# A change to a kernel

A Trainium2 kernel in raw Bass. Each change is traced through the code before it is run; then its result is given, and at the end why.

## The inputs

From the reference program:

~~~python
kernel_name = 'mk_gnn_resnorm_d1_gnn_r32_53ad30'
_drawn_inputs = setup_inputs
def setup_inputs(seed: int=0):
    np.random.seed(seed)
    _w = jnp.asarray
    def _rec_inputs():
        import jax
        import jax.numpy as jnp
        _gk = jax.random.key(seed)
        x = -0.0005121 + 1.001 * jax.random.normal(jax.random.fold_in(_gk, 1), (3125, 64), jnp.float32)
        _s = jax.random.randint(jax.random.fold_in(_gk, 2), (25000,), 0, 3125, jnp.int32)
        _d = jax.random.randint(jax.random.fold_in(_gk, 3), (25000,), 0, 3125, jnp.int32)
        _loop = jnp.arange(3125, dtype=jnp.int32)
        src = jnp.concatenate([_s, _d, _loop])
        dst = jnp.concatenate([_d, _s, _loop])
        _o = jnp.argsort(dst, stable=True)
        src = src[_o]
        dst = dst[_o]
        edge_weight1 = 0.000614103 + 0.999867 * jax.random.normal(jax.random.fold_in(_gk, 12), (53125, 1), jnp.float32)
        return (x, src, dst, edge_weight1)
    x, src, dst, edge_weight1 = _rec_inputs()
    def _L0_gnn_setup():
        import jax, jax.numpy as jnp
        import numpy as np
        N_NODES = 50000
        N_EDGES = 25000
        IN_C, HID_C, OUT_C = (64, 128, 64)
        def _mp_layer(x, src, dst, edge_attr, W, b):
            n = x.shape[0]
            loops = jnp.arange(n, dtype=src.dtype)
            src2 = jnp.concatenate([src, loops])
            dst2 = jnp.concatenate([dst, loops])
            ea2 = jnp.concatenate([edge_attr, jnp.zeros((n, edge_attr.shape[1]), dtype=edge_attr.dtype)], axis=0)
            x_i = x[dst2]
            x_j = x[src2]
            msg = jnp.concatenate([x_i, x_j, ea2], axis=1) @ W + b
            agg = jax.ops.segment_sum(msg, dst2, num_segments=n)
            return jax.nn.relu(agg)
        key = jax.random.key(seed)
        k = jax.random.split(key, 8)
        x = jax.random.normal(k[0], (N_NODES, IN_C), dtype=jnp.float32)
        edge_index = jax.random.randint(k[1], (2, N_EDGES), 0, N_NODES, dtype=jnp.int64)
        edge_attr = jax.random.normal(k[2], (N_EDGES, 1), dtype=jnp.float32)
        s1 = 1.0 / np.sqrt(2 * IN_C + 1)
        s2 = 1.0 / np.sqrt(2 * HID_C + 1)
        W1 = jax.random.uniform(k[3], (2 * IN_C + 1, HID_C), jnp.float32, -s1, s1)
        b1 = jax.random.uniform(k[4], (HID_C,), jnp.float32, -s1, s1)
        W2 = jax.random.uniform(k[5], (2 * HID_C + 1, OUT_C), jnp.float32, -s2, s2)
        b2 = jax.random.uniform(k[6], (OUT_C,), jnp.float32, -s2, s2)
        return {'x': x, 'edge_index': edge_index, 'edge_attr': edge_attr, 'W1': W1, 'b1': b1, 'W2': W2, 'b2': b2}
    _L0_gnn_all = _L0_gnn_setup()
    _L0_gnn_in = {k: v for k, v in _L0_gnn_all.items() if k in ('W1', 'b1', 'W2', 'b2')}
    del _L0_gnn_all
    return {'x': x, 'src': src, 'dst': dst, 'edge_weight1': edge_weight1, 'L0_gnn_W1': _L0_gnn_in['W1'], 'L0_gnn_b1': _L0_gnn_in['b1'], 'L0_gnn_W2': _L0_gnn_in['W2'], 'L0_gnn_b2': _L0_gnn_in['b2']}
def setup_inputs(seed=0):
    import zlib
    import numpy as np
    out = dict(_drawn_inputs(seed))
    spreads = {}
    factors = {}
    for name, (base, spread) in spreads.items():
        noise = np.random.default_rng([zlib.crc32(name.encode()), seed]).standard_normal(out[name].shape)
        drawn = base * np.exp(spread * noise) if base else spread * noise
        out[name] = jnp.asarray(drawn.astype(out[name].dtype))
    for name, factor in factors.items():
        out[name] = (out[name] * factor).astype(out[name].dtype)
    return out
~~~

## The kernel

This version passes the check below. Parts that the changes do not touch are left out, as marked.

~~~python
import concourse.bass as bass
from concourse import mybir
from contextlib import ExitStack
FP32 = mybir.dt.float32
BF16 = mybir.dt.bfloat16
I32 = mybir.dt.int32
FP16 = mybir.dt.float16
ALU = mybir.AluOpType
ACT = mybir.ActivationFunctionType
AX = mybir.AxisListType
N = 3125
C = 64
HID = 128
Q = 125
G = N // Q
EPS = 1e-5
SLOTS = 128
LOOPS = 5
WD = 5
K = N // WD
J = K // Q
PW = 3 * C
XC = C + 1
XW = 3 * XC
WINDOWS = G * G
SET = 8
NSETS = -(-WINDOWS // SET)
EP = 3
EPILOGUES = tuple((a, min(a + EP, G)) for a in range(0, G, EP))
LEAD = 4
KEY_BLOCK = {1: 7, 2: 22, 3: 38, 4: 48}
SUM_SET = {0: 10, 1: 17, 2: 29, 3: 45, 4: 54}
TURN = (18, 25, 32, 41, 50, 60, 69, 78, 82)
def set_size(k):
    return min(SET, WINDOWS - k * SET)
def last_set(g):
    return (g * G + G - 1) // SET
def turn_block(i):
    return TURN[i]
def last_set_block(g):
    return (g * G + G - 1) // SET
XA = 12
KB = 12
VROWS = EP * KB
VFROM = 128 - VROWS
VHALF = 64
ROUND = 12582912.0
LIFT = 64.0
CODE = 128.0
MID = N // 2
BATCHES = ((0, 6), (6, 12), (12, 16), (16, 19), (19, 22), (22, 25))
def gnn(nc, x, x_tiles, dst, edges, edge_attr, W1, b1, W2, b2, out, E):
    EC = E // Q
    BG = max(b - a for a, b in BATCHES)
    with ExitStack() as ctx:
        def sb(name, shape, dt):
            return ctx.enter_context(nc.sbuf_tensor(name, shape, dt))
        def pb(name, shape, dt):
            return ctx.enter_context(nc.psum_tensor(name, shape, dt))
        def sem(name):
            return ctx.enter_context(nc.semaphore(name))
        se_dram = nc.dram_tensor("se_scratch", [N], FP32, kind="Internal").ap()
# ... lines 63 to 68 left out
        iota2 = sb("iota2", [128, SLOTS, 2], BF16)
        thr_neg = sb("thr_neg", [Q, J], FP32)
        x_nat = sb("x_nat", [Q, G, C], FP32)
        base = sb("base", [Q, G, C], FP32)
        se = sb("se", [Q, G], FP32)
        se_rest = sb("se_rest", [Q, G, 2], FP32)
        stats_flat = sb("stats", [Q, VFROM + G * KB], BF16)
        stats = stats_flat[:, VFROM:VFROM + G * KB].rearrange("p (g k) -> p g k", g=G)
        adj = sb("adj", [128, G * G * Q + 1], BF16)
        adj4 = adj[:, 0:G * G * Q].rearrange("p (g h e) -> p g h e", g=G, h=G)
        still = adj[:, 4 * G * Q:4 * G * Q + 512]
        assert 4 * G >= (LEAD + 3) * SET
        free = [G * G * Q]
        def tail(shape, dt):
            n = 1
            for s in shape[1:]:
                n *= s
            n *= 2 if dt in (FP32, I32) else 1
            free[0] -= n + n % 2
            ap = adj[0:shape[0], free[0] - free[0] % 2:free[0] - free[0] % 2 + n]
            free[0] -= free[0] % 2
            if dt is not BF16:
                ap = ap.bitcast(dt)
            if len(shape) == 3:
                ap = ap.rearrange("p (a b) -> p a b", a=shape[1])
            return ap
        se_w = tail([Q, J, WD], FP32)
        se_junk = tail([Q, J * WD, SLOTS], BF16)
        attrs = tail([Q, J, SLOTS], FP32)
        d_f = tail([Q, J, SLOTS], FP32)
        off_idx = tail([Q, J], I32)
        sums_group = free[0] // (G * Q)
        pairs = tail([Q, J, 2 * SLOTS], I32)
        q_f = tail([Q, J, SLOTS], FP32)
        lo_f = tail([Q, J, SLOTS], FP32)
        hi_f = tail([Q, J, SLOTS], FP32)
        m_f = tail([Q, J, SLOTS], FP32)
        key_f = tail([Q, J, SLOTS], FP32)
        assert free[0] // (G * Q) > 5 * (J - 2) + 2
        x_rest = tail([Q, G, C], FP32)
        dst_rows = tail([Q, EC + 2], I32)
        rows16 = tail([Q, EC + 1], FP16)
        edge_of = tail([Q, J, 2], FP32)
        block_of = tail([Q, J], FP32)
        row16 = tail([Q, J, EC + 1], FP16)
        iota5 = tail([Q, Q], FP16)
        thr_mid = tail([Q, J], FP32)
        past = tail([Q, J, Q], FP16)
        pick = tail([Q, J, Q], FP16)
        brows = tail([128, HID], FP32)
        brest = tail([128, 2, HID], FP32)
        bpart = tail([128, 3, HID], BF16)
        junk = tail([Q, J, EC], BF16)
        cnt2 = tail([Q, J], FP32)
        assert free[0] // (G * Q) > 5 and sums_group > 5 * (J - 1) + 2
        keys = sb("keys", [128, WINDOWS, 2], BF16)
        keyl, keyr = keys[:, :, 0], keys[:, :, 1]
        oh = [sb(f"oh{s}", [128, SET, Q, 2], BF16) for s in range(3)]
        x3_flat = sb("x3", [Q, G * XW + 1], BF16)
        x3 = x3_flat[:, 0:G * XW].rearrange("p (g c) -> p g c", g=G)
        z3 = sb("z3", [Q, G, PW], BF16)
        u = [sb(f"u{s}", [Q, EP, 2 * C + 1], FP32) for s in range(2)]
        vt = sb("vt", [128, Q], BF16)
        turn = sb("turn", [128, EP * Q], FP32)
        turn_last = oh[1][:, :, :, :].rearrange("p a b c -> p (a b c)").bitcast(FP32)
        def flat(i):
            return turn_last if i == len(EPILOGUES) - 1 else turn[:, :]
        used = [0]
        def late(shape):
            n = 2
            for d in shape[1:]:
                n *= d
            ap = x3_flat[:, used[0]:used[0] + n].bitcast(FP32)
            used[0] += n
            if len(shape) == 3:
                ap = ap.rearrange("p (a b) -> p a b", a=shape[1])
            return ap
# ... lines 146 to 162 left out
        acc = [pb(f"acc{s}", [128, 512], FP32) for s in range(2)]
        epb = pb("epb", [128, 2, 512], FP32)
        def z_cols(n):
            return epb[0:Q, 0, 0:n * 2 * C].rearrange("p (m c) -> p m c", c=2 * C)
        def bank2(g):
            s = g % 6
            return pset[s // 2][:, s % 2, 0:PW] if s < 4 else acc[5 - s][:, 0:PW]
        MW = C + 2
        BANK_GROUPS = 512 // MW
        NBANK = -(-G // BANK_GROUPS)
        gz_dram = nc.dram_tensor("gz_scratch", [N, C], FP32, kind="Internal").ap()
# ... lines 174 to 176 left out
        free[0] = G * G * Q
# ... lines 178 to 215 left out
        xnat_in = [sem("xnat_in0"), sem("xnat_in1")]
# ... lines 217 to 231 left out
        dist_ready = sem("dist_ready")
        keyt_done = sem("keyt_done")
# ... lines 234 to 241 left out
        sech = sem("se_chain")
        se_parts = sem("se_parts")
        se_ready = sem("se_ready")
        dch = sem("dve_chain")
        oh_ready = sem("oh_ready")
        built = sem("built")
        evac = sem("evac")
        loops_ready = sem("loops_ready")
        zeros_ready = sem("zeros_ready")
        hi_ready = sem("hi_ready")
        rest_ready = sem("rest_ready")
        mid_ready = sem("mid_ready")
        acc_done = sem("acc_done")
        acc_read = sem("acc_read")
        u_ready = sem("u_ready")
        t_ready = sem("t_ready")
        ut_ready = sem("ut_ready")
        h_ready = sem("h_ready")
        ht_ready = sem("ht_ready")
        zp_ready = sem("zp_ready")
        z3_ready = sem("z3_ready")
# ... lines 263 to 269 left out
        def _(gp):
# ... lines 271 to 290 left out
            gp.iota(pairs[:, :, 2 * (SLOTS - LOOPS):2 * SLOTS].rearrange("p j (e t) -> p j e t", t=2),
                    [[Q * WD, J], [1, WD], [0, 2]], base=0, channel_multiplier=WD).then_inc(loops_ready, 1)
            gp.memset(vt[:, :], 0.0).then_inc(zeros_ready, 1)
            gp.memset(bw[:, :, :], 0.0).then_inc(zeros_ready, 1)
            gp.memset(stats_flat[:, 0:VFROM], 0.0).then_inc(zeros_ready, 1)
            gp.memset(x3[:, :, C:XC], 1.0).then_inc(consts, 1)
            gp.memset(x3[:, :, XC + C:2 * XC], 0.0).then_inc(consts, 1)
            gp.memset(x3[:, :, 2 * XC + C:3 * XC], 0.0).then_inc(consts, 1)
            def gather_edges(j):
                gp.wait_ge(off_ready, j + 1)
                gp.indirect_dma_start(pairs[:, j, 0:2 * (SLOTS - LOOPS)], None, edges,
                                      bass.IndirectOffsetOnAxis(off_idx[:, j:j + 1], 0)).then_inc(pairs_in[j], 16)
            def gather_attrs(j):
                gp.indirect_dma_start(attrs[:, j, 0:SLOTS - LOOPS], None, edge_attr,
                                      bass.IndirectOffsetOnAxis(off_idx[:, j:j + 1], 0)).then_inc(attrs_in[j], 16)
# ... lines 306 to 313 left out
            def split_sums(j):
# ... lines 315 to 318 left out
                gp.wait_ge(se_in[j], 16)
                gp.tensor_copy(s0, v.unsqueeze(2).broadcast_to(wide)).then_inc(sech, 1)
                gp.wait_ge(sech, 4 * j + 1)
                gp.tensor_tensor(r[:, :, 0], v, s0[:, :, 0], ALU.subtract).then_inc(sech, 1)
                gp.wait_ge(sech, 4 * j + 2)
                gp.tensor_copy(s1, r[:, :, 0:1].broadcast_to(wide)).then_inc(sech, 1)
                gp.wait_ge(sech, 4 * j + 3)
                gp.tensor_tensor(r[:, :, 1], r[:, :, 0], s1[:, :, 0], ALU.subtract).then_inc(sech, 1)
                gp.wait_ge(sech, 4 * j + 4)
                gp.tensor_copy(s2, r[:, :, 1:2].broadcast_to(wide)).then_inc(se_parts, 1)
            for j in range(J):
                split_sums(j)
            gp.wait_ge(flag_ready, 1)
            missed = gp.value_load(flag[0:1, 0:1], min_val=0, max_val=1)
            with gp.If(missed):
                gp.wait_ge(o_out[0], 16 * ((len(BATCHES) + 1) // 2))
                gp.wait_ge(o_out[1], 16 * (len(BATCHES) // 2))
                gp.memset(g_free[:, 0:1], 0.0).then_inc(g_sems["base_ready"], 1)
                gp.memset(g_free[:, 1:2], 0.0).then_inc(g_sems["z_stored"], 16)
# ... lines 338 to 358 left out
        def _(dve):
            chain = [0]
            def link(ins):
                chain[0] += 1
                ins.then_inc(dch, 1)
                dve.wait_ge(dch, chain[0])
            dve.memset(still, 0.0).then_inc(still_ready, 1)
            dve.wait_ge(dst_in, 16)
            dve.wait_ge(pick_consts, 2)
            dve.tensor_tensor(edge_of, dst_rows[:, 0:2].unsqueeze(1).broadcast_to([Q, J, 2]),
                              block_of.unsqueeze(2).broadcast_to([Q, J, 2]), ALU.subtract).then_inc(pickch, 1)
            dve.wait_ge(pickch, 1)
            def pick_row(j):
                dve.tensor_scalar(past[:, j, :], iota5, edge_of[:, j, 1:2], None, ALU.is_gt).then_inc(pickch, 1)
                dve.wait_ge(pickch, j + 2)
                dve.scalar_tensor_tensor(out=pick[:, j, :], in0=iota5, scalar=edge_of[:, j, 0:1],
                                         in1=past[:, j, :], op0=ALU.is_gt, op1=ALU.subtract).then_inc(pick_ready, 1)
            def row_bank(j):
                return pset[j // 2][0:Q, j % 2, :] if j < 4 else epb[0:Q, 0, :]
            def offset(j):
                if j == 0:
                    dve.wait_ge(rows_done, 1)
                    row = row_bank(0)
                else:
                    dve.wait_ge(rows_copied, j)
                    row = row16[:, j, :]
                link(dve.tensor_scalar(junk[:, j, :], row[:, 0:EC], thr_mid[:, j:j + 1], None, ALU.is_lt, ALU.add,
                                       accum_out=cnt2[:, j:j + 1]))
                dve.scalar_tensor_tensor(out=off_idx[:, j:j + 1], in0=row[:, EC:EC + 1], scalar=float(EC),
                                         in1=cnt2[:, j:j + 1], op0=ALU.mult, op1=ALU.add).then_inc(off_ready, 1)
            pick_row(0)
            pick_row(1)
# ... lines 391 to 396 left out
            def key_distances(j):
                dve.wait_ge(pairs_in[j], 16)
                dve.wait_ge(loops_ready, 2)
                dve.tensor_scalar(d_f[:, j, :], pairs[:, j, 1::2], thr_neg[:, j:j + 1], None, ALU.add)
                link(dve.tensor_scalar(q_f[:, j, :], pairs[:, j, 0::2], -float(Q // 2), 1.0 / Q, ALU.add, ALU.mult))
            def key_tiles(j):
                link(dve.tensor_scalar(hi_f[:, j, :], q_f[:, j, :], ROUND, LIFT - ROUND, ALU.add, ALU.add))
            def key_sums(j):
                link(dve.scalar_tensor_tensor(out=m_f[:, j, :], in0=d_f[:, j, :], scalar=1.0 / WD, in1=hi_f[:, j, :],
                                              op0=ALU.mult, op1=ALU.add))
                dve.tensor_tensor(lo_f[:, j, :], q_f[:, j, :], hi_f[:, j, :], ALU.subtract)
                dve.scalar_tensor_tensor(out=key_f[:, j, :], in0=d_f[:, j, :], scalar=float(WD - 1), in1=m_f[:, j, :],
                                         op0=ALU.is_le, op1=ALU.mult).then_inc(key_ready, 1)
            def attr_sums(j, r0, r1):
                dve.wait_ge(attrs_in[j], 16)
                for r in range(r0, r1):
                    dve.scalar_tensor_tensor(out=se_junk[:, j * WD + r, :], in0=d_f[:, j, :], scalar=float(r),
                                             in1=attrs[:, j, :], op0=ALU.is_equal, op1=ALU.mult,
                                             accum_out=se_w[:, j, r:r + 1]).then_inc(se_ready, 1)
            def onehots(k):
                n = set_size(k)
                if k >= 3:
                    dve.wait_ge(built, k - 2)
                dve.tensor_tensor(
                    out=oh[k % 3][:, 0:n, :, :],
                    in0=iota2[:, 0:Q, :].unsqueeze(1).broadcast_to([128, n, Q, 2]),
                    in1=keys[:, k * SET:k * SET + n, :].unsqueeze(2).broadcast_to([128, n, Q, 2]),
                    op=ALU.is_equal).then_inc(oh_ready, 1)
            def rest_of_x(i, a, b):
                dve.wait_ge(xs_ready, i + 1)
                dve.tensor_tensor(x_rest[:, a:b, :], x_nat[:, a:b, :], x3[:, a:b, 0:C], ALU.subtract).then_inc(xs_rest, 1)
            def low_of_x(i, a, b):
                dve.wait_ge(xm_ready, i + 1)
                dve.tensor_tensor(x3[:, a:b, 2 * XC:2 * XC + C], x_rest[:, a:b, :], x3[:, a:b, XC:XC + C], ALU.subtract)\
                   .then_inc(xl_ready, 1)
            def bias_rest(k):
                before = brows[VHALF:128, :] if k == 0 else brest[VHALF:128, k - 1, :]
                dve.wait_ge(bp_ready, k + 1)
                dve.tensor_tensor(brest[VHALF:128, k, :], before, bpart[VHALF:128, k, :], ALU.subtract).then_inc(br_ready, 1)
            def reduce_sums(g):
                i, m = divmod(g, EP)
                dve.wait_ge(acc_done, g + 1)
                if i >= 2 and m == 0:
                    dve.wait_ge(t_ready, i - 1)
                dve.tensor_reduce(u[i % 2][:, m, C:2 * C + 1], acc[g % 2][0:Q, 0:XW].rearrange("p (t c) -> p c t", t=3), AX.X, ALU.add)\
                   .then_inc(acc_read, 1)
            def z_rest(i):
                a, b = EPILOGUES[i]
                n = b - a
                dve.wait_ge(hi_ready, i + 1)
                dve.tensor_tensor(u[i % 2][:, 0:n, 0:C], z_cols(n)[:, :, 0:C], z3[:, a:b, 0:C], ALU.subtract)\
                   .then_inc(rest_ready, 1)
            def z_low(i):
                a, b = EPILOGUES[i]
                dve.wait_ge(mid_ready, i + 1)
                dve.tensor_tensor(z3[:, a:b, 2 * C:3 * C], u[i % 2][:, 0:b - a, 0:C], z3[:, a:b, C:2 * C], ALU.subtract)\
                   .then_inc(z3_ready, 1)
            rest_of_x(0, 0, XA)
            key_distances(0)
# ... lines 456 to 468 left out
            for k in range(5, NSETS):
# ... lines 470 to 477 left out
                for j in range(1, J):
                    if k == KEY_BLOCK[j] + 2:
                        dve.wait_ge(dist_ready, j)
                        key_tiles(j)
                    if k == KEY_BLOCK[j] + 3:
# ... lines 483 to 485 left out
                        attr_sums(j, k - SUM_SET[j], k - SUM_SET[j] + 1)
                for g in range(G):
                    if k == last_set_block(g) + 6:
                        reduce_sums(g)
                for i in range(len(EPILOGUES)):
                    if k == turn_block(i) + 9:
                        z_rest(i)
                    if k == turn_block(i) + 14:
                        z_low(i)
            last = len(EPILOGUES) - 1
            reduce_sums(G - 2)
            z_low(last - 2)
            fc = [0]
            def fpost(ins):
                fc[0] += 1
                ins.then_inc(fch, 1)
            def flink(ins):
                fpost(ins)
                dve.wait_ge(fch, fc[0])
            def base_of(a, b):
                def over(t):
                    return t.unsqueeze(2).broadcast_to([Q, b - a, C])
                def along(k):
                    return b2w2[:, k:k + 1, :].broadcast_to([Q, b - a, C])
                late_part = f_t[:, 0:b - a, :]
                dve.tensor_tensor(base[:, a:b, :], base[:, a:b, :], along(0), ALU.add)
                flink(dve.tensor_tensor(late_part, over(se[:, a:b]), along(1), ALU.mult))
                flink(dve.tensor_tensor(base[:, a:b, :], base[:, a:b, :], over(stats[:, a:b, 0]), ALU.mult))
                flink(dve.tensor_tensor(base[:, a:b, :], base[:, a:b, :], late_part, ALU.add))
            reduce_sums(G - 1)
            dve.wait_ge(b2_in, 16 * 2)
            for j in range(J):
                dve.wait_ge(se_in[j], 16)
            base_of(0, BATCHES[1][1])
            base_of(BATCHES[1][1], BATCHES[2][1])
            z_rest(last - 1)
            z_low(last - 1)
            z_rest(last)
            z_low(last)
            dve.tensor_reduce(deg_sum[:, :], stats[:, :, 0], AX.X, ALU.add).then_inc(deg_ready, 1)
            na = 0
            for i, (a, b) in enumerate(BATCHES):
# ... lines 528 to 579 left out
            with dve.If(missed):
                dve.wait_ge(o_out[0], 16 * ((len(BATCHES) + 1) // 2))
                dve.wait_ge(o_out[1], 16 * (len(BATCHES) // 2))
                chain = [0]
                def link(ins):
                    chain[0] += 1
                    ins.then_inc(g_sems["fin"], 1)
                    dve.wait_ge(g_sems["fin"], chain[0])
                dve.wait_ge(g_sems["consts"], 3)
                dve.wait_ge(g_sems["loaded"], 16 * 6)
                for layer in range(2):
# ... lines 591 to 603 left out
                    if layer == 0:
                        with dve.Fori(0, G) as g:
                            dve.wait_ge(g_sems["base_ready"], g + 1)
                            dve.tensor_scalar(g_v[:, 0:1], g_sum[:, bass.ds(g, 1), C + 1], 1.0, None, ALU.add)\
                               .then_inc(g_sems["u_ready"], 1)
                            dve.tensor_copy(g_v[:, 1:2], g_sum[:, bass.ds(g, 1), C])
                            dve.tensor_tensor(g_u[:, C:2 * C].unsqueeze(1), g_sum[:, bass.ds(g, 1), 0:C],
                                              x_nat[:, bass.ds(g, 1), :], ALU.add)
                            dve.wait_ge(g_sems["u_ready"], 2 * g + 1)
                            dve.tensor_scalar(g_u[:, 0:C].unsqueeze(1), x_nat[:, bass.ds(g, 1), :], g_v[:, 0:1], None, ALU.mult)\
                               .then_inc(g_sems["u_ready"], 1)
                            dve.wait_ge(g_sems["zs_ready"], g + 1)
                            dve.scalar_tensor_tensor(out=g_t1, in0=epb[0:Q, 0, C:2 * C], scalar=g_v[:, 0:1],
                                                     in1=g_zs[:, 0:C], op0=ALU.mult, op1=ALU.add).then_inc(g_sems["t1_ready"], 1)
                dve.wait_ge(g_sems["base_ready"], G + 1)
                bc = lambda t: t[:, :].unsqueeze(2).broadcast_to([Q, G, C])
# ... lines 620 to 637 left out
        def _(act):
            act.preload_act_table_set("natural_log_exp_and_others")
            act.wait_ge(dst_in, 16)
            act.activation(rows16[:, 0:EC], dst_rows[:, 2:EC + 2], ACT.Copy, bias=-float(MID)).then_inc(rowsf_ready, 1)
            def copy_row(j):
                act.wait_ge(rows_done, j + 1)
                row = pset[j // 2][0:Q, j % 2, :] if j < 4 else epb[0:Q, 0, :]
                act.activation(row16[:, j, :], row[:, 0:EC + 1], ACT.Copy).then_inc(rows_copied, 1)
            copy_row(1)
            copy_row(2)
            def cast_bias(k):
                if k == 0:
                    act.wait_ge(b_in, 16 * 2 * EP)
                else:
                    act.wait_ge(br_ready, k)
                act.activation(bpart[VHALF:128, k, :], brows[VHALF:128, :] if k == 0 else brest[VHALF:128, k - 1, :], ACT.Copy).then_inc(bp_ready, 1)
            def cast_x(i, a, b):
                act.wait_ge(xnat_in[i], 16)
                act.activation(x3[:, a:b, 0:C], x_nat[:, a:b, :], ACT.Copy).then_inc(xs_ready, 1)
            def cast_middle_x(i, a, b):
                act.wait_ge(xs_rest, i + 1)
                act.activation(x3[:, a:b, XC:XC + C], x_rest[:, a:b, :], ACT.Copy).then_inc(xm_ready, 1)
            cast_x(0, 0, XA)
            for j in range(3, J):
# ... lines 662 to 664 left out
            def copy_keys(bank, j):
                act.wait_ge(keyt_done, j + 1)
                act.activation(keyl[:, j * Q:(j + 1) * Q], bank[:, 0:Q], ACT.Copy, scale=float(Q),
                               bias=float(Q // 2) + Q * LIFT + CODE)
                act.activation(keyr[:, j * Q:(j + 1) * Q], bank[:, Q:2 * Q], ACT.Copy, scale=float(WD),
                               bias=CODE - WD * LIFT).then_inc(keys_ready, 1)
            copy_keys(acc[0][:, 0:2 * Q], 0)
            cast_bias(1)
            def distances(j):
                act.wait_ge(pairs_in[j], 16)
                act.wait_ge(loops_ready, 2)
                act.wait_ge(pick_consts, 4)
                act.activation(d_f[:, j, :], pairs[:, j, 1::2], ACT.Identity, bias=thr_neg[:, j:j + 1])
                act.activation(q_f[:, j, :], pairs[:, j, 0::2], ACT.Copy, scale=1.0 / Q, bias=-float(Q // 2) / Q)\
                   .then_inc(dist_ready, 1)
            def evacuate(k):
                w, end = k * SET, k * SET + set_size(k)
                if w <= sums_group * G < end:
                    for j in range(J):
                        act.wait_ge(se_out[j], 16)
                if w <= 6 * G < end:
                    act.wait_ge(bw_in, 16 * 3 * EP)
                act.wait_ge(built, k + 1)
                rows = pset[k % 2][0:Q, :, :].rearrange("p b (w c) -> p (b w) c", c=128)
                while w < end:
                    g, i = divmod(w, G)
                    n = min(end - w, G - i)
                    ins = act.activation(adj4[0:Q, g, :, i * WD:(i + n) * WD].rearrange("p h (w e) -> p h w e", e=WD),
                                         rows[:, w - k * SET:w - k * SET + n, 0:WD * G].rearrange("p w (h e) -> p h w e", h=G),
                                         ACT.Copy)
                    w += n
                ins.then_inc(evac, 1)
            def scale_x(i):
                a, b = EPILOGUES[i]
                for s in xnat_in:
                    act.wait_ge(s, 16)
                act.wait_ge(acc_read, b)
                if i >= 2:
                    act.wait_ge(z3_ready, i - 1)
                act.activation(stats[:, a:b, 0:3], u[i % 2][:, 0:b - a, 2 * C:2 * C + 1].broadcast_to([Q, b - a, 3]), ACT.Copy)
                for m in range(b - a):
                    ins = act.activation(u[i % 2][:, m, 0:C], x_nat[:, a + m, :], ACT.Copy, scale=u[i % 2][:, m, 2 * C:2 * C + 1])
                ins.then_inc(u_ready, 1)
            def copy_turned(i):
                n = (EPILOGUES[i][1] - EPILOGUES[i][0]) * Q
                act.wait_ge(t_ready, i + 1)
                if i == 0:
                    act.wait_ge(zeros_ready, 2)
                act.activation(flat(i)[:, 0:n], epb[:, 0, 0:n], ACT.Copy)
                act.activation(vt[VHALF:128, :], epb[VHALF:128, 1, 0:Q], ACT.Copy).then_inc(ut_ready, 1)
            def copy_hidden(i):
                n = (EPILOGUES[i][1] - EPILOGUES[i][0]) * Q
                act.wait_ge(h_ready, i + 1)
                act.activation(flat(i)[:, 0:n], epb[:, 0, 0:n], ACT.Relu).then_inc(ht_ready, 1)
            def cast_high(i):
                a, b = EPILOGUES[i]
                act.wait_ge(zp_ready, i + 1)
                act.activation(base[:, a:b, :], z_cols(b - a)[:, :, C:2 * C], ACT.Copy)
                act.activation(z3[:, a:b, 0:C], z_cols(b - a)[:, :, 0:C], ACT.Copy).then_inc(hi_ready, 1)
            def cast_middle(i):
                a, b = EPILOGUES[i]
                act.wait_ge(rest_ready, i + 1)
                act.activation(z3[:, a:b, C:2 * C], u[i % 2][:, 0:b - a, 0:C], ACT.Copy).then_inc(mid_ready, 1)
            evacuate(0)
            cast_x(1, XA, G)
            for k in range(1, LEAD):
                evacuate(k)
            cast_middle_x(1, XA, G)
            for b in range(NSETS):
                if b + LEAD < NSETS:
                    evacuate(b + LEAD)
                if b == 3:
                    cast_bias(2)
                for j in range(1, J):
                    if b == KEY_BLOCK[j] - 5:
                        distances(j)
                for j in range(1, J):
                    if b == KEY_BLOCK[j]:
                        copy_keys(epb[:, 0, 0:2 * Q], j)
                for i in range(len(EPILOGUES)):
                    if b == turn_block(i) - 2:
                        scale_x(i)
                    if b == turn_block(i):
                        copy_turned(i)
                    if b == turn_block(i) + 1:
                        copy_hidden(i)
                    if b == turn_block(i) + 2:
                        cast_high(i)
                    if b == turn_block(i) + 6:
                        cast_middle(i)
            last = len(EPILOGUES) - 1
            scale_x(last)
            copy_hidden(last - 1)
            cast_high(last - 1)
            copy_turned(last)
            cast_middle(last - 1)
            copy_hidden(last)
            cast_high(last)
            cast_middle(last)
            na = 0
            for i, (a, b) in enumerate(BATCHES):
# ... lines 766 to 772 left out
                act.wait_ge(fact, na + 3)
                act.activation(f_y[:, 0:n], f_g[:, 0:n], ACT.Exp, scale=-0.5).then_inc(fact, 1)
                na += 4
            act.wait_ge(flag_ready, 1)
            missed = act.value_load(flag[0:1, 0:1], min_val=0, max_val=1)
            with act.If(missed):
                act.wait_ge(o_out[0], 16 * ((len(BATCHES) + 1) // 2))
                act.wait_ge(o_out[1], 16 * (len(BATCHES) // 2))
                with act.Fori(0, G) as g:
                    act.wait_ge(g_sems["t_ready"], g + 1)
                    act.activation(g_ut, epb[:, 0, 0:Q], ACT.Copy)
                    act.activation(g_vt, epb[0:2, 0, Q:2 * Q], ACT.Copy).then_inc(g_sems["ut_ready"], 1)
                    act.wait_ge(g_sems["h_ready"], g + 1)
                    act.activation(g_ht, epb[:, 0, 256:256 + Q], ACT.Relu).then_inc(g_sems["ht_ready"], 1)
                    act.wait_ge(g_sems["zp_ready"], g + 1)
                    act.wait_ge(g_sems["base_ready"], g + 1)
                    act.wait_ge(g_sems["z_stored"], 16 * (g + 1))
                    act.activation(g_zs, epb[0:Q, 0, 0:3 * C], ACT.Copy).then_inc(g_sems["zs_ready"], 1)
                act.wait_ge(g_sems["fin"], 4)
                act.activation(ge[:, :, :], go[:, :, :], ACT.Exp).then_inc(g_sems["fin_act"], 1)
# ... lines 793 to 796 left out
                act.wait_ge(g_sems["fin"], 11)
                act.activation(gw[:, :], gs[:, :], ACT.Sqrt, scale=1.0 / C, bias=EPS).then_inc(g_sems["fin_act"], 1)
        @block.tensor
        def _(pe):
            def keep_going(n):
                for _ in range(n):
                    pe.matmul(epb[:, 1, :], still[:, 0:128], still, start=True, stop=True)
# ... lines 804 to 812 left out
            def turn_keys(bank, j):
                pe.wait_ge(key_ready, j + 1)
                pe.transpose(bank[:, 0:Q], lo_f[:, j, :], ident[0:Q, 0:Q])
                pe.transpose(bank[:, Q:2 * Q], key_f[:, j, :], ident[0:Q, 0:Q]).then_inc(keyt_done, 1)
            keep_going(9)
            turn_keys(acc[0], 0)
            keep_going(4)
            def build(k):
                if k >= 2:
                    pe.wait_ge(evac, k - 1)
                pe.wait_ge(oh_ready, k + 1)
                for i in range(set_size(k)):
                    ins = pe.matmul(pset[k % 2][0:Q, i // 4, i % 4 * 128:i % 4 * 128 + WD * G],
                                    oh[k % 3][:, i, :, 0], oh[k % 3][:, i, :, 1], start=True, stop=True)
                ins.then_inc(built, 1)
            def layer1(g, h0, h1):
                if h0 == 0:
                    pe.wait_ge(evac, last_set(g) + 1)
                    if g == 0:
                        pe.wait_ge(xm_ready, 1)
                        pe.wait_ge(xl_ready, 1)
                        pe.wait_ge(keys_ready, 1)
                    if g >= 2:
                        pe.wait_ge(acc_read, g - 1)
                for h in range(h0, h1):
                    if g == 0 and h == XA:
                        pe.wait_ge(xm_ready, 2)
                        pe.wait_ge(xl_ready, 2)
                    ins = pe.matmul(acc[g % 2][0:Q, 0:XW], adj4[0:Q, g, h, :], x3[:, h, :],
                                    start=(h == 0), stop=(h == G - 1))
                if h1 == G:
                    ins.then_inc(acc_done, 1)
            def turn_sums(i):
                a, b = EPILOGUES[i]
                pe.wait_ge(u_ready, i + 1)
                pe.wait_ge(se_parts, (b - 1) // 5 + 1)
                pe.wait_ge(rest_ready, i)
                if i == 0:
                    pe.wait_ge(zeros_ready, 3)
                keys_before = [j for j in range(1, J) if KEY_BLOCK[j] <= turn_block(i)]
                if keys_before:
                    pe.wait_ge(keys_ready, keys_before[-1] + 1)
                for m in range(b - a):
                    pe.transpose(epb[:, 0, m * Q:(m + 1) * Q], u[i % 2][:, m, 0:2 * C], ident[0:Q, 0:Q])
                pe.matmul(epb[:, 1, 0:Q], stats_flat[:, VFROM + b * KB - 128:VFROM + b * KB], ident16[0:Q, :], start=True, stop=True)\
                  .then_inc(t_ready, 1)
            def hidden(i):
                groups = EPILOGUES[i][1] - EPILOGUES[i][0]
                n = groups * Q
                if i == 0:
                    pe.wait_ge(w_in, 16 * 3)
                    pe.wait_ge(bw_in, 16 * 3 * EP)
                pe.wait_ge(ut_ready, i + 1)
                pe.matmul(epb[:, 0, 0:n], w1c[:, :], flat(i)[:, 0:n], start=True, stop=False)
                for m in range(groups):
                    ins = pe.matmul(epb[:, 0, m * Q:(m + 1) * Q], bw[:, EP - groups + m, :], vt[:, :],
                                    start=False, stop=(m == groups - 1))
                ins.then_inc(h_ready, 1)
            def messages(i):
                a, b = EPILOGUES[i]
                pe.wait_ge(ht_ready, i + 1)
                for m in range(b - a):
                    ins = pe.matmul(z_cols(b - a)[:, m, :], flat(i)[:, m * Q:(m + 1) * Q], w2c[:, :], start=True, stop=True)
                ins.then_inc(zp_ready, 1)
            def layer2(g, h0, h1):
                for h in range(h0, h1):
                    ins = pe.matmul(bank2(g)[0:Q, :], adj4[0:Q, g, h, :], z3[:, h, :],
                                    start=(h == 0), stop=(h == G - 1))
                if h1 == G:
                    ins.then_inc(acc2_done, 1)
            for k in range(LEAD):
                build(k)
                if k >= 1:
                    keep_going(1)
            for b in range(NSETS):
                if 0 < b < NSETS - LEAD:
# ... lines 889 to 897 left out
                for j in range(1, J):
                    if b == KEY_BLOCK[j]:
                        pe.wait_ge(rest_ready, len([i for i in range(len(EPILOGUES)) if turn_block(i) + 2 < b]))
                        turn_keys(epb[:, 0, :], j)
                for i in range(len(EPILOGUES)):
# ... lines 903 to 909 left out
            known = EPILOGUES[last - 1][0]
            pe.wait_ge(z3_ready, last - 1)
            layer2(0, 0, known)
            hidden(last - 1)
# ... lines 914 to 918 left out
            hidden(last)
            pe.wait_ge(acc_read, G)
            layer2(4, 0, known)
            messages(last)
            layer2(5, 0, known)
            pe.wait_ge(z3_ready, last + 1)
            for g in range(6):
                layer2(g, known, G)
            for g in range(6, G):
                pe.wait_ge(acc2_read, g - 5)
                layer2(g, 0, G)
                if g == BATCHES[0][1]:
                    pe.wait_ge(deg_ready, 1)
                    pe.wait_ge(rest_ready, last + 1)
                    pe.matmul(epb[0:1, 0, 0:1], deg_sum[:, :], ones_f[:, :], start=True, stop=True).then_inc(degs_ready, 1)
            pe.wait_ge(flag_ready, 1)
            missed = pe.value_load(flag[0:1, 0:1], min_val=0, max_val=1)
            with pe.If(missed):
                pe.wait_ge(o_out[0], 16 * ((len(BATCHES) + 1) // 2))
                pe.wait_ge(o_out[1], 16 * (len(BATCHES) // 2))
                pe.wait_ge(g_sems["consts"], 3)
                pe.wait_ge(g_sems["loaded"], 16 * 6)
                for layer in range(2):
# ... lines 942 to 958 left out
                    if layer == 0:
                        with pe.Fori(0, G) as g:
                            pe.wait_ge(g_sems["u_ready"], 2 * g + 2)
                            pe.transpose(epb[:, 0, 0:Q], g_u, ident[0:Q, 0:Q])
                            pe.transpose(epb[0:2, 0, Q:2 * Q], g_v[:, :], ident[0:Q, 0:Q]).then_inc(g_sems["t_ready"], 1)
                            pe.wait_ge(g_sems["ut_ready"], g + 1)
                            pe.matmul(epb[:, 0, 256:256 + Q], w1c[:, :], g_ut, start=True, stop=False)
                            pe.matmul(epb[:, 0, 256:256 + Q], g_bw1, g_vt, start=False, stop=True).then_inc(g_sems["h_ready"], 1)
                            pe.wait_ge(g_sems["ht_ready"], g + 1)
# ... lines 968 to 970 left out
        def _(sp):
            sp.dma_start(dst_rows, dst).then_inc(dst_in, 16)
            sp.wait_ge(dst_in, 16)
            sp.dma_start(x_nat[:, 0:XA, :], x_tiles[:, 0:XA, :]).then_inc(xnat_in[0], 16)
            sp.dma_start(w1c[:, :], W1[0:2 * C, :]).then_inc(w_in, 16)
            sp.dma_start(w2c[:, 0:C], W2[HID:2 * HID, :]).then_inc(w_in, 16)
            sp.dma_start(w2c[:, C:2 * C], W2[0:HID, :]).then_inc(w_in, 16)
            row_b1 = b1.rearrange("(a n) -> a n", a=1)
            row_w1 = W1[2 * C:2 * C + 1, :]
            sp.dma_start(brows[VHALF:VFROM + 3, :], row_b1.broadcast_to([VFROM + 3 - VHALF, HID])).then_inc(b_in, 16)
            sp.dma_start(brows[VFROM + 3:VFROM + KB, :], row_w1.broadcast_to([KB - 3, HID])).then_inc(b_in, 16)
            for m in range(1, EP):
                at_m = VFROM + m * KB
                sp.dma_start(brows[at_m:at_m + 3, :], row_b1.broadcast_to([3, HID])).then_inc(b_in, 16)
                sp.dma_start(brows[at_m + 3:at_m + KB, :], row_w1.broadcast_to([KB - 3, HID])).then_inc(b_in, 16)
            sp.wait_ge(pairs_in[0], 16)
# ... lines 987 to 1026 left out
def kernel(x, src, dst, edge_weight1, L0_gnn_W1, L0_gnn_b1, L0_gnn_W2, L0_gnn_b2):
# ... lines 1028 to 1032 left out
    E = src.shape[0]
# ... lines 1034 to 1041 left out
    for name, a in (("x", x), ("x_tiles", x_tiles), ("dst", dst_rows), ("edges", edges), ("edge_attr", attr), ("W1", L0_gnn_W1), ("b1", L0_gnn_b1),
# ... lines 1043 to 1045 left out
        args.append(nc.dram_tensor(f"in_{name}", a.shape, _mybir.dt.from_np(a.dtype), kind="ExternalInput").ap())
    out = nc.dram_tensor("out_0", [N, C], _mybir.dt.float32, kind="ExternalOutput").ap()
# ... lines 1048 to 1051 left out
~~~

## The check

Each version is built for the chip and then run in the instruction-level simulator with its race detector on. The run must end, and the outputs must be finite and agree with the reference within bounds. A version can fail by a data race, a semaphore race, a deadlock, NaN or inf, wrong values, a read of memory that it has not written, or a refusal by the build. The simulator fills memory that was never written with NaN and refuses most reads of bytes that still belong to an earlier tile.

## Change 1, to the kernel above

~~~diff
--- before.py
+++ after.py
@@ -28,8 +28,9 @@
 EP = 3
 EPILOGUES = tuple((a, min(a + EP, G)) for a in range(0, G, EP))
 LEAD = 4
-KEY_BLOCK = {1: 7, 2: 22, 3: 38, 4: 48}
-SUM_SET = {0: 10, 1: 17, 2: 29, 3: 45, 4: 54}
+KEY_BLOCK = {1: 7, 2: 22, 3: 37, 4: 45}
+DIST_BLOCK = {1: 2, 2: 17, 3: 30, 4: 34}
+SUM_SET = {0: 10, 1: 17, 2: 29, 3: 36, 4: 42}
 TURN = (18, 25, 32, 41, 50, 60, 69, 78, 82)
 def set_size(k):
     return min(SET, WINDOWS - k * SET)
@@ -37,6 +38,10 @@
     return (g * G + G - 1) // SET
 def turn_block(i):
     return TURN[i]
+BAND = 8
+BANDS = tuple((a, min(a + BAND, G)) for a in range(0, G, BAND))
+def scale_block(i):
+    return max(last_set_block(EPILOGUES[i][1] - 1) + 7, TURN[i - 2] + 14 if i >= 2 else 0)
 def last_set_block(g):
     return (g * G + G - 1) // SET
 XA = 12
@@ -75,9 +80,9 @@
         stats_flat = sb("stats", [Q, VFROM + G * KB], BF16)
         stats = stats_flat[:, VFROM:VFROM + G * KB].rearrange("p (g k) -> p g k", g=G)
         adj = sb("adj", [128, G * G * Q + 1], BF16)
-        adj4 = adj[:, 0:G * G * Q].rearrange("p (g h e) -> p g h e", g=G, h=G)
-        still = adj[:, 4 * G * Q:4 * G * Q + 512]
-        assert 4 * G >= (LEAD + 3) * SET
+        bands = [adj[:, a * G * Q:b * G * Q].rearrange("p (h e) -> p h e", h=G) for a, b in BANDS]
+        assert BAND * G % SET == 0
+        still = adj[:, BAND * G * Q:BAND * G * Q + 512]
         free = [G * G * Q]
         def tail(shape, dt):
             n = 1
@@ -97,14 +102,12 @@
         attrs = tail([Q, J, SLOTS], FP32)
         d_f = tail([Q, J, SLOTS], FP32)
         off_idx = tail([Q, J], I32)
-        sums_group = free[0] // (G * Q)
         pairs = tail([Q, J, 2 * SLOTS], I32)
         q_f = tail([Q, J, SLOTS], FP32)
         lo_f = tail([Q, J, SLOTS], FP32)
         hi_f = tail([Q, J, SLOTS], FP32)
         m_f = tail([Q, J, SLOTS], FP32)
         key_f = tail([Q, J, SLOTS], FP32)
-        assert free[0] // (G * Q) > 5 * (J - 2) + 2
         x_rest = tail([Q, G, C], FP32)
         dst_rows = tail([Q, EC + 2], I32)
         rows16 = tail([Q, EC + 1], FP16)
@@ -120,7 +123,8 @@
         bpart = tail([128, 3, HID], BF16)
         junk = tail([Q, J, EC], BF16)
         cnt2 = tail([Q, J], FP32)
-        assert free[0] // (G * Q) > 5 and sums_group > 5 * (J - 1) + 2
+        scratch_band = free[0] // (G * Q) // BAND
+        assert scratch_band * BAND * G > (max(KEY_BLOCK[J - 1] + 4, SUM_SET[J - 1] + WD)) * SET
         keys = sb("keys", [128, WINDOWS, 2], BF16)
         keyl, keyr = keys[:, :, 0], keys[:, :, 1]
         oh = [sb(f"oh{s}", [128, SET, Q, 2], BF16) for s in range(3)]
@@ -248,6 +252,7 @@
         evac = sem("evac")
         loops_ready = sem("loops_ready")
         zeros_ready = sem("zeros_ready")
+        degrees_ready = sem("degrees_ready")
         hi_ready = sem("hi_ready")
         rest_ready = sem("rest_ready")
         mid_ready = sem("mid_ready")
@@ -409,6 +414,8 @@
                                          op0=ALU.is_le, op1=ALU.mult).then_inc(key_ready, 1)
             def attr_sums(j, r0, r1):
                 dve.wait_ge(attrs_in[j], 16)
+                if j:
+                    dve.wait_ge(dist_ready, j)
                 for r in range(r0, r1):
                     dve.scalar_tensor_tensor(out=se_junk[:, j * WD + r, :], in0=d_f[:, j, :], scalar=float(r),
                                              in1=attrs[:, j, :], op0=ALU.is_equal, op1=ALU.mult,
@@ -440,6 +447,17 @@
                     dve.wait_ge(t_ready, i - 1)
                 dve.tensor_reduce(u[i % 2][:, m, C:2 * C + 1], acc[g % 2][0:Q, 0:XW].rearrange("p (t c) -> p c t", t=3), AX.X, ALU.add)\
                    .then_inc(acc_read, 1)
+            def scale_x(i):
+                a, b = EPILOGUES[i]
+                n = b - a
+                if i == 0:
+                    for s in xnat_in:
+                        dve.wait_ge(s, 16)
+                if i >= 2:
+                    dve.wait_ge(z3_ready, i - 1)
+                dve.wait_ge(acc_read, b)
+                dve.tensor_tensor(u[i % 2][:, 0:n, 0:C], x_nat[:, a:b, :],
+                                  u[i % 2][:, 0:n, 2 * C:2 * C + 1].broadcast_to([Q, n, C]), ALU.mult).then_inc(u_ready, 1)
             def z_rest(i):
                 a, b = EPILOGUES[i]
                 n = b - a
@@ -492,9 +510,13 @@
                         z_rest(i)
                     if k == turn_block(i) + 14:
                         z_low(i)
+                for i in range(len(EPILOGUES)):
+                    if k == scale_block(i):
+                        scale_x(i)
             last = len(EPILOGUES) - 1
             reduce_sums(G - 2)
             z_low(last - 2)
+            scale_x(last - 1)
             fc = [0]
             def fpost(ins):
                 fc[0] += 1
@@ -513,6 +535,7 @@
                 flink(dve.tensor_tensor(base[:, a:b, :], base[:, a:b, :], over(stats[:, a:b, 0]), ALU.mult))
                 flink(dve.tensor_tensor(base[:, a:b, :], base[:, a:b, :], late_part, ALU.add))
             reduce_sums(G - 1)
+            scale_x(last)
             dve.wait_ge(b2_in, 16 * 2)
             for j in range(J):
                 dve.wait_ge(se_in[j], 16)
@@ -679,32 +702,23 @@
                    .then_inc(dist_ready, 1)
             def evacuate(k):
                 w, end = k * SET, k * SET + set_size(k)
-                if w <= sums_group * G < end:
+                if w == scratch_band * BAND * G:
                     for j in range(J):
                         act.wait_ge(se_out[j], 16)
-                if w <= 6 * G < end:
                     act.wait_ge(bw_in, 16 * 3 * EP)
                 act.wait_ge(built, k + 1)
+                n = end - w
                 rows = pset[k % 2][0:Q, :, :].rearrange("p b (w c) -> p (b w) c", c=128)
-                while w < end:
-                    g, i = divmod(w, G)
-                    n = min(end - w, G - i)
-                    ins = act.activation(adj4[0:Q, g, :, i * WD:(i + n) * WD].rearrange("p h (w e) -> p h w e", e=WD),
-                                         rows[:, w - k * SET:w - k * SET + n, 0:WD * G].rearrange("p w (h e) -> p h w e", h=G),
-                                         ACT.Copy)
-                    w += n
+                c = w // (BAND * G)
+                at_w = (w - c * BAND * G) * WD
+                ins = act.activation(bands[c][0:Q, :, at_w:at_w + n * WD].rearrange("p h (w e) -> p h w e", e=WD),
+                                     rows[:, 0:n, 0:WD * G].rearrange("p w (h e) -> p h w e", h=G), ACT.Copy)
                 ins.then_inc(evac, 1)
-            def scale_x(i):
+            def copy_degrees(i):
                 a, b = EPILOGUES[i]
-                for s in xnat_in:
-                    act.wait_ge(s, 16)
                 act.wait_ge(acc_read, b)
-                if i >= 2:
-                    act.wait_ge(z3_ready, i - 1)
-                act.activation(stats[:, a:b, 0:3], u[i % 2][:, 0:b - a, 2 * C:2 * C + 1].broadcast_to([Q, b - a, 3]), ACT.Copy)
-                for m in range(b - a):
-                    ins = act.activation(u[i % 2][:, m, 0:C], x_nat[:, a + m, :], ACT.Copy, scale=u[i % 2][:, m, 2 * C:2 * C + 1])
-                ins.then_inc(u_ready, 1)
+                act.activation(stats[:, a:b, 0:3], u[i % 2][:, 0:b - a, 2 * C:2 * C + 1].broadcast_to([Q, b - a, 3]), ACT.Copy)\
+                   .then_inc(degrees_ready, 1)
             def copy_turned(i):
                 n = (EPILOGUES[i][1] - EPILOGUES[i][0]) * Q
                 act.wait_ge(t_ready, i + 1)
@@ -736,14 +750,14 @@
                 if b == 3:
                     cast_bias(2)
                 for j in range(1, J):
-                    if b == KEY_BLOCK[j] - 5:
+                    if b == DIST_BLOCK[j]:
                         distances(j)
                 for j in range(1, J):
                     if b == KEY_BLOCK[j]:
                         copy_keys(epb[:, 0, 0:2 * Q], j)
                 for i in range(len(EPILOGUES)):
                     if b == turn_block(i) - 2:
-                        scale_x(i)
+                        copy_degrees(i)
                     if b == turn_block(i):
                         copy_turned(i)
                     if b == turn_block(i) + 1:
@@ -753,7 +767,7 @@
                     if b == turn_block(i) + 6:
                         cast_middle(i)
             last = len(EPILOGUES) - 1
-            scale_x(last)
+            copy_degrees(last)
             copy_hidden(last - 1)
             cast_high(last - 1)
             copy_turned(last)
@@ -825,6 +839,8 @@
                     ins = pe.matmul(pset[k % 2][0:Q, i // 4, i % 4 * 128:i % 4 * 128 + WD * G],
                                     oh[k % 3][:, i, :, 0], oh[k % 3][:, i, :, 1], start=True, stop=True)
                 ins.then_inc(built, 1)
+            def block_of_adj(g, h):
+                return bands[g // BAND][0:Q, h, g % BAND * Q:(g % BAND + 1) * Q]
             def layer1(g, h0, h1):
                 if h0 == 0:
                     pe.wait_ge(evac, last_set(g) + 1)
@@ -838,13 +854,14 @@
                     if g == 0 and h == XA:
                         pe.wait_ge(xm_ready, 2)
                         pe.wait_ge(xl_ready, 2)
-                    ins = pe.matmul(acc[g % 2][0:Q, 0:XW], adj4[0:Q, g, h, :], x3[:, h, :],
+                    ins = pe.matmul(acc[g % 2][0:Q, 0:XW], block_of_adj(g, h), x3[:, h, :],
                                     start=(h == 0), stop=(h == G - 1))
                 if h1 == G:
                     ins.then_inc(acc_done, 1)
             def turn_sums(i):
                 a, b = EPILOGUES[i]
                 pe.wait_ge(u_ready, i + 1)
+                pe.wait_ge(degrees_ready, i + 1)
                 pe.wait_ge(se_parts, (b - 1) // 5 + 1)
                 pe.wait_ge(rest_ready, i)
                 if i == 0:
@@ -876,7 +893,7 @@
                 ins.then_inc(zp_ready, 1)
             def layer2(g, h0, h1):
                 for h in range(h0, h1):
-                    ins = pe.matmul(bank2(g)[0:Q, :], adj4[0:Q, g, h, :], z3[:, h, :],
+                    ins = pe.matmul(bank2(g)[0:Q, :], block_of_adj(g, h), z3[:, h, :],
                                     start=(h == 0), stop=(h == G - 1))
                 if h1 == G:
                     ins.then_inc(acc2_done, 1)
~~~

### Trace

1. The diff, in order.
 - Constants: `KEY_BLOCK` 3 and 4 become 37 and 45, `DIST_BLOCK` is new, `SUM_SET` 3 and 4 become 36 and 42; `BAND`, `BANDS` and `scale_block` are added.
 - `adj4` becomes `bands`; `still` moves to `BAND * G * Q`.
 - `sums_group` and three asserts go; `scratch_band` and one assert arrive.
 - Semaphore `degrees_ready` is new.
 - `attr_sums` waits `dist_ready` for j > 0.
 - `scale_x` moves from ScalarE to VectorE, with calls in the loop and two after it.
 - `evacuate` writes `bands`, with the scratch waits at one set.
 - `copy_degrees` replaces the rest of the old ScalarE `scale_x`.
 - `block_of_adj` feeds `layer1` and `layer2`; `turn_sums` also waits `degrees_ready`.

2. Build asserts. E = 53125, EC = 425. `tail` runs down from 78125: se_w 78074, se_junk 74874, attrs 73594, d_f 72314, off_idx 72304, pairs 69744, five key tiles 63344, x_rest 60144, dst_rows 59290, rows16 58864, edge_of 58844, block_of 58834, row16 56704, iota5 56578, thr_mid 56568, past 55942, pick 55316, brows 55060, brest 54548, bpart 54164, junk 52038, cnt2 52028. 52028 // 3125 = 16, so `scratch_band` = 2. The assert is 2·8·25 = 400 > max(49, 47)·8 = 392, and it holds. 200 % 8 = 0 also holds.

3. Does the band layout agree between writer and reader? Bands are groups 0-8, 8-16, 16-24 and 24-25. Window w goes to column (w − 200c)·5 of each row h. Window 30 is group 1, i = 5: column 150 = 125 + 25, inside the reader's 125:250. Set 25 starts at w = 200, c = 1, column 0. The last set, k = 78, has w = 624, c = 3, column 120, n = 1, in a band of row width 125; `block_of_adj(24, h)` reads 0:125. No set straddles a band. The access pattern keeps dim 0 as partitions plus three free dims, as before with n = 8.

4. Can ScalarE writes of a later set meet PE reads of an earlier group in one band? They interleave in range, but set columns and group columns are distinct elements. `pe.wait_ge(evac, last_set(g) + 1)` orders all sets that hold columns of g. No shared byte remains unordered.

5. `still` is at 25000..25512, in band 1, first written by evacuate(25). It used to be at 12500, first written by evacuate(12). Some uses may sit in left-out lines, but the overwrite is only later than it was. The tail begins at 52028, so the region is clear of it.

6. Scratch overwritten by band 2 starts at w = 400, evacuate(50), on ScalarE at b = 46. Are all scratch readers finished? Just before, at b = 45, `copy_keys(..., 4)` waits `keyt_done` 5. That follows PE's transposes of lo_f and key_f, which follow VectorE's key_sums(4). q_f, hi_f, m_f, pairs and x_rest are then dead. `se_out[j]` for all j is waited, which places every attr_sums read of d_f and attrs before the write, with se_w stored. `bw_in` covers the bpart DMAs. The store code is left out; the wait names it. Band 3 (from 75000) comes later still. The scratch is covered.

7. Does evacuate(50) wait for something that needs it? attr_sums(4) runs at VectorE k = 42..46 and needs `dist_ready` 4, from ScalarE b = 34. Onehots at those k need `built` up to 44. Neither needs evacuate(50). SP's exact queue order is left out.

8. `turn_keys` at the new blocks: b = 37 waits `rest_ready` for TURN < 35, which is 3, so z_rest(2) at k = 41; key_sums(3) is at 40. onehots(41) needs `built` 39, reached by PE at b = 35 if each block builds b + LEAD. b = 45 waits `rest_ready` 4, so z_rest(3) at k = 50; onehots(50) needs built 48, from b = 43. Its `hi_ready` 4 comes from ScalarE b = 43.
 On the way VectorE runs reduce_sums(13) at 43 + 6 = 49, so layer1(13) must be finished before PE's b = 45 stop. Its place is left out. The passing code bounds it: at b = 22, `turn_keys` waited for z_rest(0) at k = 27, behind reduce_sums(6) at 21 + 6 = 27. So layer1(6) was finished by one block past its last set. The same offset gives b = 44 for group 13. The cycle does not form.

9. VectorE `scale_x`: scale_block is 16, 25, 35, 44, 53, 63, 72, 81 for i = 0..7. i = 7 falls outside k ≤ 78 and is called after the loop, as is i = 8. Each runs one step after its last reduce_sums (+6).
 PE may stop at TURN for `u_ready`. For i = 2, b = 32 against k = 35: onehots(35) needs built 33, PE's b = 29. For i = 4, b = 50 against k = 53: needs built 51, from b = 46; reduce_sums(14) at 52 needs layer1(14) by b = 47. For i = 6, b = 69 against k = 72: needs built 70. For i = 7, z_low(6) before it needs ScalarE's b = 75, ahead of copy_turned at 78. All run through.

10. `scale_x` hazards. Column 2C is written by reduce_sums on the same engine. The Trainium skill's VectorE page warns that the drain between VectorE operations does not make a same-engine read after write safe; `dve.wait_ge(acc_read, b)` waits for the reductions. The old contents of u columns 0:C were last used by z_low(i−2); `z3_ready` i − 1 is waited (scale_x(2) waits 1, from k = 32; scale_x(8) waits 7, from the z_low(6) just before). PE's read in turn_sums(i−2) precedes via hi_ready and rest_ready. The xnat waits at i = 0 cover the later trips. Operands are fp32 SBUF [125, n, 64], one broadcast, all from partition 0.

11. `copy_degrees`: reads column 2C after acc_read b. reduce_sums(i+2) overwrites it only after `t_ready` i + 1, which follows `degrees_ready` i + 1 in turn_sums. The stats matmul waits that semaphore. Later VectorE reads of stats come behind `hi_ready` increments; ScalarE is strict FIFO on the Trainium skill's PSUM page, so copy_degrees(i) stands before cast_high(i).

12. epb bank 0 without the old ScalarE-side ordering: turn_sums(i) waits `rest_ready` i, and z_rest waits hi_ready, so both readers of the previous z are finished. Keys: TURN[3] = 41 waits keys_ready 4 and TURN[4] = 50 waits 5. onehots(46) needs keys 3 from b = 37; onehots(62) needs keys 4 from b = 45.

13. The moved `attr_sums(3)` at 36 precedes key_tiles(3) at 39, which used to supply the dist_ready ordering; the added `dve.wait_ge(dist_ready, j)` replaces it. ScalarE's d_f write precedes the q_f activation that increments.

14. Weighing: no fault was found. The riskiest new access is evacuate(50)'s write across all of band 2 over the scratch, closed by `act.wait_ge(se_out[j], 16)` with `act.wait_ge(keyt_done, j + 1)` one block before. Residual doubt lies in left-out PE and SP lines, and in any unseen use of adj4. The forecast is a pass.

Verdict before the run: it passes the check (chance of passing: 85 in 100).

### Result

The version passed the check. It also gave the right result on a Trainium2 chip.

## Why change 1 passed

A near version failed with a data race:

~~~text
PsumBankConflict: PSUM bank conflict (core 0): Activation READ(epb) and the earlier PE WRITE(epb) both use PSUM bank 6, partitions 0-31, and nothing orders them: the earlier instruction is PE instruction #661 and engine Activation is only synchronized with PE instructions through #643.
Prior Instruction I-2375 :  PE Matmult out=[dt.float32@epb_set+125:[[1024, 128], [1, 125]]] in=[dt.float32@ident_set:[[128, 125], [1, 125]], dt.float32@adj_set+32056:[[39063, 125], [1, 128]]] start_tensor_calc=True stop_tensor_calc=True is_transpose=True tile_size=(128, 128) tile_position=(0, 0)  update:S[keyt_done]++1
[cut]
~~~

From that version to this one:

~~~diff
--- before.py
+++ after.py
@@ -29,6 +29,7 @@
 EPILOGUES = tuple((a, min(a + EP, G)) for a in range(0, G, EP))
 LEAD = 4
-KEY_BLOCK = {1: 7, 2: 22, 3: 34, 4: 42}
-SUM_SET = {0: 10, 1: 17, 2: 29, 3: 36, 4: 41}
+KEY_BLOCK = {1: 7, 2: 22, 3: 37, 4: 45}
+DIST_BLOCK = {1: 2, 2: 17, 3: 30, 4: 34}
+SUM_SET = {0: 10, 1: 17, 2: 29, 3: 36, 4: 42}
 TURN = (18, 25, 32, 41, 50, 60, 69, 78, 82)
 def set_size(k):
@@ -414,4 +415,6 @@
             def attr_sums(j, r0, r1):
                 dve.wait_ge(attrs_in[j], 16)
+                if j:
+                    dve.wait_ge(dist_ready, j)
                 for r in range(r0, r1):
                     dve.scalar_tensor_tensor(out=se_junk[:, j * WD + r, :], in0=d_f[:, j, :], scalar=float(r),
@@ -748,5 +751,5 @@
                     cast_bias(2)
                 for j in range(1, J):
-                    if b == KEY_BLOCK[j] - 5:
+                    if b == DIST_BLOCK[j]:
                         distances(j)
                 for j in range(1, J):
~~~

The easiest place to break was the move of `KEY_BLOCK` 3 and 4. `turn_keys` transposes into bank 0 of `epb`, which the epilogues also fill and ScalarE reads.

The guarding line is `pe.wait_ge(rest_ready, len([i for i in range(len(EPILOGUES)) if turn_block(i) + 2 < b]))`. It counts only epilogues whose turn block plus 2 lies strictly below b. At b = 37, 32 + 2 < 37, so it waits for 3. At b = 45, 41 + 2 < 45, so it waits for 4. `z_rest(i)` follows `hi_ready`, and thus every ScalarE read of that epilogue's bank 0.

The near version had `3: 34`. There 34 < 34 is false, the wait fell to 2, and epilogue 2 was still open. The message's source offset, `adj_set+32056`, is 384 fp32 elements past the start of `key_f` (63344 / 2 = 31672). That is j = 3, so the write is the second transpose of `turn_keys` for j = 3. The reader is likely `copy_hidden(2)`, set at block 33, ahead of `copy_keys` at 34; the message does not name it. Block 42 would miss epilogue 3 in the same way (43 < 42 is false; not run alone).

The code and message show the missing order. The Trainium skill's PSUM page gives the rule that two engines must not use one bank and quadrant at once.

The trace in hindsight. The forecast was right. Step 8 decided it, with the counts 3 and 4, but tested them only for a cycle. No step asked whether they guard `turn_keys` against open ScalarE reads; step 12 argued that for `turn_sums` alone.

Step 8, "reached by PE at b = 35 if each block builds b + LEAD": built 39 needs build(38), so b = 34 on that premise. Step 9, "needs built 33, PE's b = 29": build(32) gives b = 28. Step 1, "`scratch_band` and one assert arrive": two asserts arrive, the other being `assert BAND * G % SET == 0`, which step 2 checks. Step 11, "reduce_sums(i+2)": the argument of `reduce_sums` is a group, so the wait named there belongs to the groups of epilogue i + 2. None of these changes a finding.

Steps 8 and 9 rested on left-out PE lines for where builds and `layer1` stand, and step 6 on left-out stores. The pass settles, for the simulator run, the doubts about those lines, a cycle and unseen uses of `adj4`. The chip run gave the right result.

To carry over. When a block number is moved that also feeds a computed wait, recompute that wait at the new number, including equality in a strict comparison, and check that it still covers every open reader of the shared PSUM bank.
